# First raw version of a three-layer CIN kernel with split-precision matmuls, hand-written semaphores and a software-pipelined loop over 64 token blocks

A Trainium2 kernel in raw Bass, reviewed for correctness before it was run.

## The reference

~~~python
import numpy as np
import jax
import jax.numpy as jnp
def _softmax(x, axis=-1):
    return jax.nn.softmax(x, axis=axis)
def _gelu(x):
    return jax.nn.gelu(x, approximate=True)
def _silu(x):
    return jax.nn.silu(x)
def _sigmoid(x):
    return jax.nn.sigmoid(x)
def _layernorm(x, axis=-1, eps=1e-05):
    m = jnp.mean(x, axis=axis, keepdims=True)
    v = jnp.var(x, axis=axis, keepdims=True)
    return (x - m) / jnp.sqrt(v + eps)
def _scatter_add(tgt, idx, src, axis=0):
    return tgt.at[idx].add(src)
def _segment_sum(src, seg, n):
    return jax.ops.segment_sum(src, seg, n)
kernel_name = 'mk_rec_standalone_d1_rec_r8_8570af'
def setup_inputs(seed: int=0):
    np.random.seed(seed)
    _w = jnp.asarray
    def _rec_inputs():
        import jax
        import jax.numpy as jnp
        _rk = jax.random.key(seed)
        r_x = -0.000611745 + 1.00059 * jax.random.normal(jax.random.fold_in(_rk, 1), (512, 39, 32), jnp.float32)
        return r_x
    r_x = _rec_inputs()
    def _L0_rec_setup():
        import jax, jax.numpy as jnp
        import numpy as np
        LAYER_SIZE = [200, 200, 200]
        SPLIT_HALF = True
        key = jax.random.key(seed)
        ks = jax.random.split(key, 8)
        B, F0, D = (256, 39, 32)
        field_nums = [F0]
        for i, s in enumerate(LAYER_SIZE):
            field_nums.append(s // 2 if SPLIT_HALF and i != len(LAYER_SIZE) - 1 else s)
        inp = {'x': jax.random.normal(ks[0], (B, F0, D), dtype=jnp.float32)}
        for i, s in enumerate(LAYER_SIZE):
            fan_in = field_nums[i] * F0
            scale = float(np.sqrt(6.0 / (fan_in + s)))
            inp[f'W{i}'] = jax.random.uniform(ks[1 + i], (fan_in, s), dtype=jnp.float32, minval=-scale, maxval=scale)
            inp[f'b{i}'] = jnp.zeros((s,), dtype=jnp.float32)
        return inp
    _L0_rec_all = _L0_rec_setup()
    _L0_rec_in = {k: v for k, v in _L0_rec_all.items() if k in ('W0', 'W1', 'W2', 'b0', 'b1', 'b2')}
    del _L0_rec_all
    return {'r_x': r_x, 'L0_rec_W0': _L0_rec_in['W0'], 'L0_rec_W1': _L0_rec_in['W1'], 'L0_rec_W2': _L0_rec_in['W2'], 'L0_rec_b0': _L0_rec_in['b0'], 'L0_rec_b1': _L0_rec_in['b1'], 'L0_rec_b2': _L0_rec_in['b2']}
def reference(r_x, L0_rec_W0, L0_rec_W1, L0_rec_W2, L0_rec_b0, L0_rec_b1, L0_rec_b2):
    import jax
    import jax.numpy as jnp
    def _L0_rec_ref(x, W0, W1, W2, b0, b1, b2):
        import jax, jax.numpy as jnp
        import numpy as np
        LAYER_SIZE = [200, 200, 200]
        SPLIT_HALF = True
        Ws = [W0, W1, W2]
        bs = [b0, b1, b2]
        B, F0, D = x.shape
        hidden = x
        finals = []
        n_layers = len(LAYER_SIZE)
        for i in range(n_layers):
            z = jnp.einsum('bmd,bnd->bmnd', x, hidden).reshape(B, -1, D)
            cur = jnp.einsum('bcd,co->bod', z, Ws[i]) + bs[i][None, :, None]
            cur = jax.nn.relu(cur)
            if SPLIT_HALF and i != n_layers - 1:
                half = LAYER_SIZE[i] // 2
                hidden, direct = (cur[:, :half, :], cur[:, half:, :])
            else:
                direct = cur
                hidden = cur
            finals.append(direct)
        result = jnp.concatenate(finals, axis=1)
        return jnp.sum(result, axis=-1)
    y = _L0_rec_ref(r_x, L0_rec_W0, L0_rec_W1, L0_rec_W2, L0_rec_b0, L0_rec_b1, L0_rec_b2)
    return y
_drawn_inputs = setup_inputs
def setup_inputs(seed=0):
    import zlib
    import numpy as np
    out = dict(_drawn_inputs(seed))
    spreads = {'L0_rec_b0': (0.0, 0.1), 'L0_rec_b1': (0.0, 0.1), 'L0_rec_b2': (0.0, 0.1)}
    factors = {}
    for name, (base, spread) in spreads.items():
        noise = np.random.default_rng([zlib.crc32(name.encode()), seed]).standard_normal(out[name].shape)
        drawn = base * np.exp(spread * noise) if base else spread * noise
        out[name] = jnp.asarray(drawn.astype(out[name].dtype))
    for name, factor in factors.items():
        out[name] = (out[name] * factor).astype(out[name].dtype)
    return out
~~~

## The kernel

A first version; none has passed the check yet.

The kernel computes three compressed-interaction layers over 64 blocks of 256 tokens. VectorE forms products of field pairs, and TensorE multiplies them with weights held as float32r high and low parts, so that several fast passes come close to fp32. Layer 0 uses symmetry to cover only 20 cyclic shifts, packed three per chunk, and carries its bias through a row of ones. Layers 1 and 2 pack 100 hidden rows into 31 chunks of 128 partitions. All five queues run as software pipelines ordered by semaphores, and weight staging borrows the memory of `xb` and `z` before the main loop.

~~~python
from contextlib import ExitStack
import concourse.bass as bass
from concourse import mybir
F32 = mybir.dt.float32
F32R = mybir.dt.float32r
ALU = mybir.AluOpType
ACT = mybir.ActivationFunctionType
P = 128
B, F, D = 512, 39, 32
O = 200
HID = 100
T = 256
TILES = T // P
BT = T // D
BLOCKS = B * D // T
TOK = B * D
SHIFTS = 3
L0_ONES = SHIFTS * F
L0_ROWS = L0_ONES + 1
L0_PAIRS = (F + 1) // 2
L0_CHUNKS = -(-L0_PAIRS // SHIFTS)
XROWS = F + SHIFTS * L0_CHUNKS - 1
MAIN = 96
TAIL = HID - MAIN
CHUNKS = 31
GROUP = 8
GROUPS = 4
TAIL_M = 7
TAIL_CHUNKS = -(-F // TAIL_M)
ONES_ROW = MAIN + TAIL_M * TAIL
BIAS_CHUNK = GROUP * (GROUPS - 1)
BATCH = 4
L0_BATCHES = [(0, 4, False), (4, 3, False)]
L12_BATCHES = [(c, min(BATCH, CHUNKS - c), c == 0) for c in range(0, CHUNKS, BATCH)]
BATCHES = {0: L0_BATCHES, 1: L12_BATCHES, 2: L12_BATCHES}
SPLITS = {l: sum(not w for _, _, w in BATCHES[l]) for l in BATCHES}
WHOLE_CHUNKS = 4
L12_SPLIT = CHUNKS - WHOLE_CHUNKS
RING = 4
PER_BLOCK = SPLITS[0] + SPLITS[1] + SPLITS[2]
DIRECT = {0: (HID, O), 1: (HID, O), 2: (0, O)}
OUT_AT = {0: 0, 1: HID, 2: 2 * HID}
OUT_COLS = 4 * HID
def split_number(layer, blk, k):
    if layer == 0:
        return k if isinstance(blk, int) and blk == 0 else SPLITS[0] + PER_BLOCK * (blk - 1) + SPLITS[1] + k
    if layer == 1:
        return SPLITS[0] + PER_BLOCK * blk + k
    last = isinstance(blk, int) and blk == BLOCKS - 1
    return SPLITS[0] + PER_BLOCK * blk + SPLITS[1] + (0 if last else SPLITS[0]) + k
def ring_slot(layer, blk, k, depth):
    assert PER_BLOCK % depth == 0
    if layer == 0:
        first = 0 if isinstance(blk, int) and blk == 0 else SPLITS[0] + SPLITS[1]
        return (first + k) % depth
    if layer == 1:
        return (SPLITS[0] + k) % depth
    return split_number(2, blk if isinstance(blk, int) else 0, k) % depth
def whole_number(layer, blk):
    return 2 * blk + layer - 1
def transpose_number(layer, blk):
    return 2 * blk + layer
def cin_kernel(nc, r_x, W0, W1, W2, b0, b1, b2, out):
    x, w0 = r_x.tensor, W0.tensor
    xt = nc.dram_tensor("x_by_field", [XROWS, TOK], F32)
    w0c = nc.dram_tensor("w0_columns_again", [F, 2 * F, O], F32)
    w0r = nc.dram_tensor("w0_rows_again", [2 * F, F, O], F32)
    xt_t, w0c_t, w0r_t = xt.ap().tensor, w0c.ap().tensor, w0r.ap().tensor
    with ExitStack() as ctx:
        def sb(name, shape, dt=F32):
            return ctx.enter_context(nc.sbuf_tensor(name, shape, dt))
        def bank(name):
            return ctx.enter_context(nc.psum_tensor(name, [P, 512], F32))
        def sem(name):
            return ctx.enter_context(nc.semaphore(name))
        w_split = {l: sb(f"w_split{l}", [P, n, 2 * O], F32R) for l, n in ((0, L0_CHUNKS), (1, L12_SPLIT), (2, L12_SPLIT))}
        w_whole = {l: sb(f"w_whole{l}", [P, WHOLE_CHUNKS, O]) for l in (1, 2)}
        xb = sb("xb", [P, CHUNKS, T])
        staged = xb[:, :, :].rearrange("p c t -> p (c t)")
        x_left = sb("x_left", [P, T])
        x_right = sb("x_right", [P, L0_CHUNKS, T])
        hid = {1: sb("hid1", [P, GROUPS, T]), 2: sb("hid2", [P, GROUPS, T])}
        z = sb("z", [P, 2, BATCH * T])
        z_whole = sb("z_whole", [P, BATCH * T])
        z_high = [sb(f"z_high{i}", [P, BATCH * T], F32R) for i in range(RING)]
        z_low = [sb(f"z_low{i}", [P, BATCH * T], F32R) for i in range(RING)]
        s = {l: sb(f"s{l}", [P, TILES, O]) for l in range(3)}
        ident = sb("ident", [P, P])
        group_b = sb("group_b", [P, TILES, BT])
        o_row = {0: sb("o_row0", [BT, HID]), 2: sb("o_row12", [BT, OUT_COLS - HID])}
        acc = {l: [bank(f"acc{l}{t}") for t in range(TILES)] for l in range(3)}
        turned = bank("turned")
        summed = bank("summed")
        xt_done = sem("xt_done")
        w0_again = [sem("w0c_done"), sem("w0r_done")]
        pairs_in = sem("pairs_in")
        xb_in = [sem(f"xb_in{g}") for g in range(GROUPS)]
        XB_COUNT = [32] * (GROUPS - 1) + [16 + 16 * TAIL_CHUNKS]
        w_in = {l: sem(f"w_in{l}") for l in range(3)}
        w_whole_in = sem("w_whole_in")
        cleared = sem("cleared")
        wz = sem("wz")
        pair_sum = sem("pair_sum")
        w_high_done = sem("w_high_done")
        w_low_done = sem("w_low_done")
        ones_set = sem("ones_set")
        ones_l0 = sem("ones_l0")
        ones_hid = sem("ones_hid")
        consts = sem("consts")
        consts_step = sem("consts_step")
        product = sem("product")
        whole = sem("whole")
        high = sem("high")
        low = sem("low")
        slots_freed = sem("slots_freed")
        whole_used = sem("whole_used")
        tile0 = [sem(f"tile0_{l}") for l in range(3)]
        second_half = [sem(f"second_half{l}") for l in range(3)]
        s_in = [sem(f"s_in{l}") for l in range(3)]
        relu_done = [sem(f"relu{l}") for l in range(3)]
        turned_in = sem("turned_in")
        hid_in = {1: sem("hid1_in"), 2: sem("hid2_in")}
        tail_in = {1: sem("tail1_in"), 2: sem("tail2_in")}
        direct_summed = [sem(f"direct_summed{l}") for l in range(3)]
        o_in = {0: sem("o0_in"), 2: sem("o12_in")}
        o_out = {0: sem("o0_out"), 2: sem("o12_out")}
        block = ctx.enter_context(nc.Block())
        Q_AT = L12_SPLIT * O
        def stage(n):
            return staged[:, 0:n * O].rearrange("p (c o) -> p c o", o=O)
        pair_w = z[:, :, :].rearrange("p a b -> p (a b)")[:, 0:L0_CHUNKS * O].rearrange("p (c o) -> p c o", o=O)
        pair_w2 = staged[:, Q_AT:Q_AT + L0_CHUNKS * O].rearrange("p (c o) -> p c o", o=O)
        @block.sync
        def _(sp):
            def turn_x(blk):
                src = [[D, F], [F * D, BT], [1, D]]
                dst = [[TOK, F], [D, BT], [1, D]]
                n2 = XROWS - F
                sp.dma_start(bass.AP(xt_t, blk * T, dst), bass.AP(x, blk * (BT * F * D), src)).then_inc(xt_done, 16)
                sp.dma_start(bass.AP(xt_t, blk * T + F * TOK, [[TOK, n2]] + dst[1:]),
                             bass.AP(x, blk * (BT * F * D), [[D, n2]] + src[1:])).then_inc(xt_done, 16)
            def load_pairs(blk):
                for k in range(SHIFTS):
                    at = slice(k * F, (k + 1) * F)
                    sp.dma_start(x_left[at, :], bass.AP(xt_t, blk * T, [[TOK, F], [1, T]])).then_inc(pairs_in, 16)
                    sp.dma_start(x_right[at, :, :],
                                 bass.AP(xt_t, blk * T + k * TOK, [[TOK, F], [SHIFTS * TOK, L0_CHUNKS], [1, T]]))\
                      .then_inc(pairs_in, 16)
            def load_xb(blk, g):
                n = min(GROUP, CHUNKS - GROUP * g)
                sp.dma_start(xb[0:MAIN, GROUP * g:GROUP * g + n, :],
                             bass.AP(xt_t, blk * T + GROUP * g * TOK, [[0, MAIN], [TOK, n], [1, T]])).then_inc(xb_in[g], 16)
                if g < GROUPS - 1:
                    sp.dma_start(xb[MAIN:P, GROUP * g:GROUP * g + n, :],
                                 bass.AP(xt_t, blk * T + CHUNKS * TOK, [[0, P - MAIN], [TOK, n], [1, T]])).then_inc(xb_in[g], 16)
                else:
                    for i in range(TAIL_CHUNKS):
                        nj = min(TAIL_M, F - TAIL_M * i)
                        sp.dma_start(xb[MAIN:MAIN + TAIL * nj, BIAS_CHUNK + i, :],
                                     bass.AP(xt_t, blk * T + TAIL_M * i * TOK, [[TOK, nj], [0, TAIL], [1, T]])).then_inc(xb_in[g], 16)
            def load_w(l, w, bias):
                wt, k = w.tensor, HID * O
                st = stage(L12_SPLIT)
                c0 = WHOLE_CHUNKS
                sp.dma_start(w_whole[l][0:MAIN, :, :], bass.AP(wt, 0, [[O, MAIN], [k, c0], [1, O]])).then_inc(w_whole_in, 16)
                sp.dma_start(w_whole[l][MAIN:P, :, :],
                             bass.AP(wt, CHUNKS * k, [[O, P - MAIN], [k, c0], [1, O]])).then_inc(w_whole_in, 16)
                sp.dma_start(st[0:MAIN, :, :], bass.AP(wt, c0 * k, [[O, MAIN], [k, L12_SPLIT], [1, O]])).then_inc(w_in[l], 16)
                for g in range(GROUPS - 1):
                    a = c0 if g == 0 else GROUP * g
                    n = GROUP * (g + 1) - a
                    sp.dma_start(st[MAIN:P, a - c0:a - c0 + n, :],
                                 bass.AP(wt, (CHUNKS + a % GROUP) * k + 32 * g * O, [[O, P - MAIN], [k, n], [1, O]]))\
                      .then_inc(w_in[l], 16)
                b_at = BIAS_CHUNK - c0
                for j in range(TAIL_M):
                    n = len(range(j, F, TAIL_M))
                    at = MAIN + TAIL * j
                    sp.dma_start(st[at:at + TAIL, b_at:b_at + n, :],
                                 bass.AP(wt, j * k + MAIN * O, [[O, TAIL], [TAIL_M * k, n], [1, O]])).then_inc(w_in[l], 16)
                sp.dma_start(st[ONES_ROW:ONES_ROW + 1, b_at, :], bass.AP(bias.tensor, 0, [[O, 1], [1, O]])).then_inc(w_in[l], 16)
            turn_x(0)
            n2 = XROWS - F
            sp.dma_start(bass.AP(w0c_t, 0, [[2 * F * O, F], [1, F * O]]), bass.AP(w0, 0, [[F * O, F], [1, F * O]])).then_inc(w0_again[0], 16)
            sp.dma_start(bass.AP(w0c_t, F * O, [[2 * F * O, F], [1, n2 * O]]), bass.AP(w0, 0, [[F * O, F], [1, n2 * O]])).then_inc(w0_again[0], 16)
            sp.dma_start(bass.AP(w0r_t, 0, [[F * O, F], [1, F * O]]), bass.AP(w0, 0, [[F * O, F], [1, F * O]])).then_inc(w0_again[1], 16)
            sp.dma_start(bass.AP(w0r_t, F * F * O, [[F * O, n2], [1, F * O]]), bass.AP(w0, 0, [[F * O, n2], [1, F * O]])).then_inc(w0_again[1], 16)
            sp.wait_ge(xt_done, 32)
            load_pairs(0)
            turn_x(1)
            sp.wait_ge(cleared, 3)
            sp.wait_ge(w0_again[0], 32)
            sp.wait_ge(w0_again[1], 32)
            for k in range(SHIFTS):
                last = len(range(k, L0_PAIRS, SHIFTS))
                at = slice(k * F, (k + 1) * F)
                sp.dma_start(pair_w[at, 0:last, :],
                             bass.AP(w0c_t, k * O, [[(2 * F + 1) * O, F], [SHIFTS * O, last], [1, O]])).then_inc(w_in[0], 16)
                c = 1 if k == 0 else 0
                sp.dma_start(pair_w2[at, c:last, :],
                             bass.AP(w0r_t, (k + SHIFTS * c) * F * O, [[(F + 1) * O, F], [SHIFTS * F * O, last - c], [1, O]]))\
                  .then_inc(w_in[0], 16)
            sp.dma_start(pair_w[L0_ONES:L0_ROWS, 0, :], bass.AP(b0.tensor, 0, [[O, 1], [1, O]])).then_inc(w_in[0], 16)
            load_w(1, W1, b1)
            sp.wait_ge(w_low_done, 2)
            sp.wait_ge(wz, 1)
            load_w(2, W2, b2)
            sp.wait_ge(xt_done, 64)
            turn_x(2)
            sp.wait_ge(product, SPLITS[0])
            load_pairs(1)
            sp.wait_ge(ones_set, 1)
            for g in range(GROUPS):
                load_xb(0, g)
            def loads(n, pairs, turn):
                sp.wait_ge(xt_done, 32 * (n + 3) if turn else 32 * BLOCKS)
                if turn:
                    turn_x(n + 3)
                if pairs:
                    sp.wait_ge(product, split_number(0, n + 1, SPLITS[0] - 1) + 1)
                    load_pairs(n + 2)
                for g in range(GROUPS):
                    sp.wait_ge(product, split_number(2, n, 2 * g) + 1)
                    load_xb(n + 1, g)
            with sp.Fori(0, BLOCKS - 3) as n:
                loads(n, True, True)
            loads(BLOCKS - 3, True, False)
            loads(BLOCKS - 2, False, False)
        @block.gpsimd
        def _(pool):
            pool.sem_inc(slots_freed, RING)
            nc.gpsimd.memset(ident[:, :], 0.0).then_inc(consts_step, 1)
            nc.gpsimd.memset(group_b[:, :, :], 1.0).then_inc(consts_step, 1)
            pool.wait_ge(consts_step, 2)
            nc.gpsimd.affine_select(out=ident[:, :], in_=ident[:, :], compare_op=ALU.not_equal, fill=1.0,
                                    base=0, pattern=[[-1, P]], channel_multiplier=1).then_inc(consts, 1)
            nc.gpsimd.affine_select(out=group_b[:, :, :], in_=group_b[:, :, :], compare_op=ALU.is_ge, fill=0.0,
                                    base=0, pattern=[[P, TILES], [-D, BT]], channel_multiplier=1).then_inc(consts_step, 1)
            pool.wait_ge(consts_step, 3)
            nc.gpsimd.affine_select(out=group_b[:, :, :], in_=group_b[:, :, :], compare_op=ALU.is_ge, fill=0.0,
                                    base=D - 1, pattern=[[-P, TILES], [D, BT]], channel_multiplier=-1).then_inc(consts, 1)
            def tail(layer, blk):
                h = hid[layer]
                pool.wait_ge(hid_in[layer], 3 * blk + 2)
                for j in range(1, TAIL_M):
                    pool.dma_start(h[MAIN + TAIL * j:MAIN + TAIL * (j + 1), GROUPS - 1, :], h[MAIN:MAIN + TAIL, GROUPS - 1, :])\
                        .then_inc(tail_in[layer], 16)
            def send(l, blk):
                pool.wait_ge(o_in[l], blk + 1)
                c0 = OUT_AT[0] if l == 0 else OUT_AT[1]
                c1 = OUT_AT[1] if l == 0 else OUT_COLS
                pool.dma_start(bass.AP(out.tensor, blk * (BT * OUT_COLS) + c0, [[OUT_COLS, BT], [1, c1 - c0]]), o_row[l][:, :])\
                    .then_inc(o_out[l], 16)
            tail(1, 0)
            send(0, 0)
            with pool.Fori(0, BLOCKS - 1) as n:
                tail(2, n)
                tail(1, n + 1)
                send(0, n + 1)
                send(2, n)
            tail(2, BLOCKS - 1)
            send(2, BLOCKS - 1)
            pool.wait_ge(o_out[0], 16 * BLOCKS)
            pool.wait_ge(o_out[2], 16 * BLOCKS)
        @block.vector
        def _(dve):
            def zeros():
                tail_chunks = stage(L12_SPLIT)[MAIN:P, BIAS_CHUNK - WHOLE_CHUNKS:L12_SPLIT, :]
                return nc.vector.memset(tail_chunks, 0.0)
            nc.vector.memset(pair_w, 0.0).then_inc(cleared, 1)
            nc.vector.memset(pair_w2, 0.0).then_inc(cleared, 1)
            zeros().then_inc(cleared, 1)
            def low_w(l, st, rows=P):
                dve.wait_ge(w_high_done, l + 1)
                hi = w_split[l][0:rows, :, 0:O].bitcast(F32)
                nc.vector.tensor_tensor(w_split[l][0:rows, :, O:2 * O], st, hi, ALU.subtract).then_inc(w_low_done, 1)
            dve.wait_ge(w_in[0], 16 * 7)
            nc.vector.tensor_tensor(pair_w[0:L0_ROWS, :, :], pair_w[0:L0_ROWS, :, :], pair_w2[0:L0_ROWS, :, :], ALU.add)\
              .then_inc(pair_sum, 1)
            low_w(0, pair_w[0:L0_ROWS, :, :], L0_ROWS)
            def products(layer, blk, b):
                c0, n, is_whole = BATCHES[layer][b]
                if layer == 0:
                    if b == 0:
                        dve.wait_ge(pairs_in, 96 * (blk + 1))
                    left = x_left[0:L0_ROWS, :].unsqueeze(1).to_broadcast([L0_ROWS, n, T])
                    right = x_right[0:L0_ROWS, c0:c0 + n, :]
                    rows = L0_ROWS
                else:
                    g = c0 // GROUP
                    if c0 == 0:
                        dve.wait_ge(hid_in[layer], 3 * blk + 1)
                    if c0 == GROUP:
                        dve.wait_ge(hid_in[layer], 3 * blk + 3)
                    if c0 == GROUP * (GROUPS - 1):
                        dve.wait_ge(tail_in[layer], 16 * (TAIL_M - 1) * (blk + 1))
                    if layer == 1 and c0 % GROUP == 0:
                        dve.wait_ge(xb_in[g], XB_COUNT[g] * (blk + 1))
                    left = hid[layer][:, g, :].unsqueeze(1).to_broadcast([P, n, T])
                    right = xb[:, c0:c0 + n, :]
                    rows = P
                if is_whole:
                    dve.wait_ge(whole_used, whole_number(layer, blk))
                    dst = z_whole[0:rows, 0:n * T].rearrange("p (c t) -> p c t", t=T)
                    nc.vector.tensor_tensor(dst, left, right, ALU.mult).then_inc(whole, 1)
                else:
                    k = b - (layer > 0)
                    dst = z[0:rows, ring_slot(layer, blk, k, 2), 0:n * T].rearrange("p (c t) -> p c t", t=T)
                    nc.vector.tensor_tensor(dst, left, right, ALU.mult).then_inc(product, 1)
            def lows(layer, blk, b):
                c0, n, _ = BATCHES[layer][b]
                k = b - (layer > 0)
                rows = L0_ROWS if layer == 0 else P
                dve.wait_ge(high, split_number(layer, blk, k) + 1)
                slot = ring_slot(layer, blk, k, RING)
                zz = z[0:rows, ring_slot(layer, blk, k, 2), 0:n * T]
                nc.vector.tensor_tensor(z_low[slot][0:rows, 0:n * T], zz, z_high[slot][0:rows, 0:n * T].bitcast(F32),
                                        ALU.subtract).then_inc(low, 1)
            def sums(layer, blk):
                for t in range(TILES):
                    dve.wait_ge(second_half[layer], TILES * blk + t + 1)
                    mine = s[layer][:, t, :]
                    nc.vector.tensor_tensor(mine, acc[layer][t][:, 0:O], mine, ALU.add).then_inc(s_in[layer], 1)
            nc.vector.memset(x_left[MAIN:P, :], 1.0).then_inc(ones_l0, 1)
            nc.vector.memset(x_right[MAIN:P, :, :], 1.0).then_inc(ones_l0, 1)
            for l in (1, 2):
                nc.vector.memset(hid[l][MAIN:P, GROUPS - 1, :], 1.0).then_inc(ones_hid, 1)
            products(0, 0, 0)
            products(0, 0, 1)
            lows(0, 0, 0)
            lows(0, 0, 1)
            low_w(1, stage(L12_SPLIT))
            dve.wait_ge(w_low_done, 2)
            zeros().then_inc(wz, 1)
            low_w(2, stage(L12_SPLIT))
            dve.wait_ge(w_low_done, 3)
            nc.vector.memset(xb[MAIN:P, BIAS_CHUNK:CHUNKS, :], 1.0).then_inc(ones_set, 1)
            sums(0, 0)
            products(1, 0, 0)
            products(1, 0, 1)
            def step(n, more):
                order = [(1, n, b) for b in range(2, len(L12_BATCHES))]
                if more:
                    order += [(0, n + 1, b) for b in range(len(L0_BATCHES))]
                order += [(2, n, b) for b in range(len(L12_BATCHES))]
                if more:
                    order += [(1, n + 1, 0), (1, n + 1, 1)]
                pending = (1, n, 1)
                for layer, blk, b in order:
                    if (layer, b) == (2, 0):
                        if not more:
                            lows(*pending)
                            pending = None
                        sums(1, n)
                        if more:
                            lows(*pending)
                            pending = None
                    products(layer, blk, b)
                    if pending:
                        lows(*pending)
                        pending = None
                    if not BATCHES[layer][b][2]:
                        pending = (layer, blk, b)
                    if (layer, b) == (2, 1) and more:
                        sums(0, n + 1)
                if not more:
                    lows(*pending)
                sums(2, n)
            with dve.Fori(0, BLOCKS - 1) as n:
                step(n, True)
            step(BLOCKS - 1, False)
        @block.scalar
        def _(act):
            def high_w(l, st, rows=P):
                nc.scalar.activation(w_split[l][0:rows, :, 0:O], st, ACT.Copy).then_inc(w_high_done, 1)
            act.wait_ge(pair_sum, 1)
            high_w(0, pair_w[0:L0_ROWS, :, :], L0_ROWS)
            def highs(layer, blk, b):
                c0, n, _ = BATCHES[layer][b]
                k = b - (layer > 0)
                rows = L0_ROWS if layer == 0 else P
                number = split_number(layer, blk, k)
                slot = ring_slot(layer, blk, k, RING)
                act.wait_ge(slots_freed, number + 1)
                act.wait_ge(product, number + 1)
                nc.scalar.activation(z_high[slot][0:rows, 0:n * T], z[0:rows, ring_slot(layer, blk, k, 2), 0:n * T],
                                     ACT.Copy).then_inc(high, 1)
            def hidden(layer, blk):
                h = hid[layer + 1]
                act.wait_ge(turned_in, transpose_number(layer, blk) + 1)
                nc.scalar.activation(h[0:MAIN, 0, :], turned[0:MAIN, 0:T], ACT.Relu)
                nc.scalar.activation(h[MAIN:P, 0, :], turned[0:P - MAIN, 0:T], ACT.Relu).then_inc(hid_in[layer + 1], 1)
                nc.scalar.activation(h[MAIN:HID, GROUPS - 1, :], turned[MAIN:HID, 0:T], ACT.Relu).then_inc(hid_in[layer + 1], 1)
                for g in range(1, GROUPS - 1):
                    nc.scalar.activation(h[MAIN:P, g, :], turned[32 * g:32 * (g + 1), 0:T], ACT.Relu)
                nc.scalar.activation(h[0:MAIN, 1:GROUPS, :], turned[0:MAIN, 0:T].unsqueeze(1).to_broadcast([MAIN, GROUPS - 1, T]),
                                     ACT.Relu).then_inc(hid_in[layer + 1], 1)
            def second_halves(layer, blk):
                act.wait_ge(direct_summed[layer], blk)
                for t in range(TILES):
                    if t == 0:
                        act.wait_ge(tile0[layer], blk + 1)
                    else:
                        act.wait_ge(slots_freed, RING + split_number(layer, blk, SPLITS[layer] - 1) + 1)
                    nc.scalar.activation(s[layer][:, t, :], acc[layer][t][:, O:2 * O], ACT.Copy).then_inc(second_half[layer], 1)
            def relu(layer, blk):
                act.wait_ge(s_in[layer], TILES * (blk + 1))
                a, b = DIRECT[layer]
                nc.scalar.activation(s[layer][:, :, a:b], s[layer][:, :, a:b], ACT.Relu).then_inc(relu_done[layer], 1)
            def results(l, blk):
                act.wait_ge(direct_summed[l], blk + 1)
                act.wait_ge(o_out[l], 16 * blk)
                c0 = OUT_AT[0] if l == 0 else OUT_AT[1]
                c1 = OUT_AT[1] if l == 0 else OUT_COLS
                nc.scalar.activation(o_row[l][:, :], summed[0:BT, c0:c1], ACT.Copy).then_inc(o_in[l], 1)
            highs(0, 0, 0)
            highs(0, 0, 1)
            act.wait_ge(w_in[1], 16 * 12)
            high_w(1, stage(L12_SPLIT))
            act.wait_ge(w_in[2], 16 * 12)
            high_w(2, stage(L12_SPLIT))
            second_halves(0, 0)
            act.wait_ge(ones_hid, 2)
            hidden(0, 0)
            relu(0, 0)
            highs(1, 0, 1)
            results(0, 0)
            def step(n, more):
                for b in range(2, len(L12_BATCHES)):
                    highs(1, n, b)
                if more:
                    highs(0, n + 1, 0)
                    highs(0, n + 1, 1)
                second_halves(1, n)
                hidden(1, n)
                relu(1, n)
                for b in range(1, len(L12_BATCHES)):
                    highs(2, n, b)
                    if b == 1 and more:
                        second_halves(0, n + 1)
                    if b == 2 and more:
                        hidden(0, n + 1)
                        relu(0, n + 1)
                    if b == 4 and more:
                        results(0, n + 1)
                if more:
                    highs(1, n + 1, 1)
                second_halves(2, n)
                relu(2, n)
                results(2, n)
            with act.Fori(0, BLOCKS - 1) as n:
                step(n, True)
            step(BLOCKS - 1, False)
        @block.tensor
        def _(pe):
            def multiply(layer, blk, b):
                c0, n, is_whole = BATCHES[layer][b]
                chunks = L0_CHUNKS if layer == 0 else CHUNKS
                rows = L0_ROWS if layer == 0 else P
                k = b - (layer > 0)
                if b == 0:
                    pe.wait_ge(s_in[layer], TILES * blk)
                if is_whole:
                    pe.wait_ge(whole, whole_number(layer, blk) + 1)
                else:
                    pe.wait_ge(low, split_number(layer, blk, k) + 1)
                slot = None if is_whole else ring_slot(layer, blk, k, RING)
                for c in range(c0, c0 + n):
                    first, end = c == 0, c == chunks - 1
                    at = (c - c0) * T
                    for t in range(TILES):
                        a = acc[layer][t]
                        tok = slice(at + t * P, at + (t + 1) * P)
                        if is_whole:
                            last = nc.tensor.matmul(a[:, 0:O], z_whole[:, tok], w_whole[layer][:, c, :], start=first, stop=False,
                                                    skip_group_check=True)
                        else:
                            w = w_split[layer][0:rows, c - (WHOLE_CHUNKS if layer else 0), :]
                            nc.tensor.matmul(a[:, 0:2 * O], z_high[slot][0:rows, tok], w, start=first, stop=False,
                                             skip_group_check=True)
                            last = nc.tensor.matmul(a[:, 0:O], z_low[slot][0:rows, tok], w[:, 0:O], start=False, stop=end,
                                                    skip_group_check=True)
                            if end and t == 0:
                                last.then_inc(tile0[layer], 1)
                last.then_inc(whole_used if is_whole else slots_freed, 1)
            def transpose(layer, blk):
                pe.wait_ge(s_in[layer], TILES * (blk + 1))
                tn = transpose_number(layer, blk)
                if layer == 1:
                    pe.wait_ge(hid_in[1], 3 * blk + 3)
                else:
                    pe.wait_ge(hid_in[2], 3 * blk)
                for t in range(TILES):
                    last = nc.tensor.transpose(turned[0:HID, t * P:(t + 1) * P], s[layer][:, t, 0:HID], ident[:, :])
                last.then_inc(turned_in, 1)
            def sum_over_d(layer, blk):
                pe.wait_ge(relu_done[layer], blk + 1)
                if layer == 1:
                    pe.wait_ge(o_in[2], blk)
                    pe.wait_ge(o_in[0], blk + 1)
                if layer == 2:
                    pe.wait_ge(o_in[0], BLOCKS if isinstance(blk, int) else blk + 2)
                a, b = DIRECT[layer]
                at = OUT_AT[layer]
                for t in range(TILES):
                    last = nc.tensor.matmul(summed[0:BT, at:at + b - a], group_b[:, t, :], s[layer][:, t, a:b],
                                            start=(t == 0), stop=(t == TILES - 1), skip_group_check=True)
                last.then_inc(direct_summed[layer], 1)
            pe.wait_ge(w_low_done, 1)
            pe.wait_ge(consts, 2)
            multiply(0, 0, 0)
            multiply(0, 0, 1)
            transpose(0, 0)
            sum_over_d(0, 0)
            pe.wait_ge(w_low_done, 3)
            pe.wait_ge(w_whole_in, 64)
            multiply(1, 0, 0)
            multiply(1, 0, 1)
            def step(n, more):
                for b in range(2, len(L12_BATCHES)):
                    multiply(1, n, b)
                if more:
                    multiply(0, n + 1, 0)
                    multiply(0, n + 1, 1)
                transpose(1, n)
                sum_over_d(1, n)
                for b in range(len(L12_BATCHES)):
                    multiply(2, n, b)
                    if b == 2 and more:
                        transpose(0, n + 1)
                    if b == 3 and more:
                        sum_over_d(0, n + 1)
                if more:
                    multiply(1, n + 1, 0)
                    multiply(1, n + 1, 1)
                sum_over_d(2, n)
            with pe.Fori(0, BLOCKS - 1) as n:
                step(n, True)
            step(BLOCKS - 1, False)
_INS = ["r_x", "L0_rec_W0", "L0_rec_W1", "L0_rec_W2", "L0_rec_b0", "L0_rec_b1", "L0_rec_b2"]
_OUTS = [((B, OUT_COLS), "float32")]
def kernel(**inputs):
    import numpy as _np
    import concourse.bacc as _bacc
    from concourse import mybir as _mybir
    from concourse.bass_utils import run_bass_kernel_spmd as _run
    nc = _bacc.Bacc("TRN2", target_bir_lowering=False, num_devices=1)
    arrays, args = {}, []
    for name in _INS:
        a = _np.ascontiguousarray(inputs[name])
        arrays[f"in_{name}_dram"] = a
        args.append(nc.dram_tensor(f"in_{name}_dram", a.shape, _mybir.dt.from_np(a.dtype), kind="ExternalInput").ap())
    for i, (shape, dtype) in enumerate(_OUTS):
        dt = _mybir.dt.from_np(_np.dtype(dtype))
        args.append(nc.dram_tensor(f"out_{i}_dram", shape, dt, kind="ExternalOutput").ap())
    cin_kernel(nc, *args)
    r = _run(nc, [arrays], core_ids=[0])
    return r.results[0]["out_0_dram"]
~~~

## The check

The check is the build for the chip, then a run in the instruction-level simulator with its race detector on. The run must end, and the outputs must be finite and agree with the reference within bounds. The ways it can end:

A. it passes
B. a data race: two accesses to the same memory (SBUF, PSUM or DRAM) that nothing orders, a PSUM bank conflict among them
C. a semaphore race: a wait that different increments can meet, or an increment or clear that is not ordered with a wait and can change what the wait sees
D. deadlock or hang: instructions wait on each other for ever, whether the build finds the cycle, the simulator stops, or the run times out
E. NaN or inf turns up in an output or on the way
F. wrong values: finite, but they differ from the reference by more than the check allows
G. a read of memory that was never written or still holds another tile's data, or an access out of bounds
H. the build refuses the kernel: no space, an operand or instruction that the hardware rules do not allow, or a check of the builder such as low-precision accumulation
I. the chip stops the program with an error

## The review, before the run

**Least trust: the ones rows of `x_left` and `x_right`.** SP runs `sp.wait_ge(xt_done, 32)` and then `load_pairs(0)`. For k = 2 that loads `at = slice(78, 117)`, so DMAs write partitions 78..116 of both buffers.

VectorE later runs `nc.vector.memset(x_left[MAIN:P, :], 1.0).then_inc(ones_l0, 1)` and the same for `x_right`. These cover partitions 96..127, so 96..116 are written by both sides.

`ones_l0` is incremented twice, and no queue ever waits on it. The only wait on `pairs_in` is inside `products(0, 0, 0)`, after the memsets.

The one link between the two sides is `dve.wait_ge(w_in[0], 16 * 7)`. Those seven DMAs are issued after `load_pairs(0)`, which orders issue only. The Trainium skill's DMA page says that one DMA's completion tells nothing of an earlier one without its own semaphore. The two writes are therefore unordered.

The likely timing is also bad. The memsets follow the W0 copies, the pair sum and `low_w(0)`, so the pairs have probably landed. Fields 18..38 of shift group 2 in block 0 would then become 1.0. The detector should report the overlap before any value is compared.

`products(0, 0, 0)` also reads row 117, which the memset wrote, with no wait between the two instructions that covers the memset. The skill's VectorE page says that a same-engine read after write is not safe without one. Elsewhere the code does wait, as in `dve.wait_ge(w_low_done, 2)` before `zeros()`. `ones_hid` and `ones_set` both have waiters.

**Other places checked**
- SBUF comes to about 204,160 bytes per partition, under roughly 208 KiB. PSUM uses 6 + 2 = 8 banks.
- Staging: `pair_w2` occupies columns 5400..6799 of 7936, clear of the 27 × 200 stage. SP waits for `cleared` 3 before writing it. W2 waits for `w_low_done` 2 and `wz`. `load_xb(0)` waits for `ones_set`.
- DMA counts: `w_in[0]` gets 3·2 + 1 = 7, and `w_in[1]` and `w_in[2]` get 1 + 3 + 7 + 1 = 12. `w_whole_in` gets 64. `pairs_in` gets 96 per block. `xb_in[3]` gets 16 + 96. All match their waits.
- `xt_done`: each `turn_x` after the first is issued only once all earlier counts are in, so no partial sum can satisfy a wait.
- `slots_freed`: Pool adds 4, then PE adds one per split batch. PE's first increment is ordered behind Pool's through `high` and `low`, so no wait is ambiguous.
- Ring: 16 splits per block divide by 2 and by 4. Layer 0 takes slots from 0 in block 0 and from 9 later, in agreement with `split_number`.
- Accumulators: `second_halves` waits for `tile0` or the last `slots_freed`. `sums` waits for `second_half`, and PE waits for `s_in` before restarting. ACT and DVE share each bank, and the wait for `second_half` orders them.
- `turned`: transposes alternate on `hid_in[1]` at 3·blk+3 and `hid_in[2]` at 3·blk.
- `summed`: layer 1 waits for `o_in[2]` and `o_in[0]`, and layer 2 waits for `o_in[0]` at blk+2, or at `BLOCKS` in the last block. Both hold.
- Layer 0 indices: the largest row is 38 + 2 + 18 = 58, below `XROWS` = 59. W0 columns stay within 59. Diagonal weights are added once because `c = 1` for k = 0.
- Apart from the bias row `ONES_ROW`, tail chunk rows that no DMA reaches hold 1.0 against zero weights, so they are finite and harmless.

**Build doubts.** The tail `xb` load pairs a `[28, 256]` destination with a `[7, 4, 256]` source. Element counts agree, but a strict shape check would refuse it. fp32 and float32r matmuls share one accumulation, with `skip_group_check=True`.

A 1%, B 82%, C 2%, D 2%, E 1%, F 3%, G 1%, H 7%, I 1%.

Forecast: B

## The result

The version failed with a data race.

~~~text
RaceCondition: Single-core race (core 0)
READ(x_left) without proper synchronization with prior op WRITE(x_left) which is DVE instruction #6, but this READ is only synchronized with DVE instructions through #4.
Prior Instruction I-380 : DVE Memset out=[dt.float32@x_left_set+24576:[[256, 32], [1, 256]]] mode=Const constant=1065353216  update:S[ones_l0]++1
Current Instruction I-385 : DVE TensorTensor wait:S[pairs_in]>=96 out=[dt.float32@z_set:[[2048, 118], [1, 1024]]] in=[dt.float32@x_left_set:[[256, 118], [0, 4], [1, 256]], dt.float32@x_right_set:[[1792, 118], [1, 1024]]] op=AluOpType.mult  update:S[product]++1
~~~

## The repair

A later version passed the same check. Against the failing version:

~~~diff
--- before.py
+++ after.py
@@ -48,14 +48,14 @@
         return SPLITS[0] + PER_BLOCK * blk + k
     last = isinstance(blk, int) and blk == BLOCKS - 1
     return SPLITS[0] + PER_BLOCK * blk + SPLITS[1] + (0 if last else SPLITS[0]) + k
-def ring_slot(layer, blk, k, depth):
-    assert PER_BLOCK % depth == 0
+def ring_slot(layer, blk, k):
+    assert PER_BLOCK % RING == 0
     if layer == 0:
         first = 0 if isinstance(blk, int) and blk == 0 else SPLITS[0] + SPLITS[1]
-        return (first + k) % depth
+        return (first + k) % RING
     if layer == 1:
-        return (SPLITS[0] + k) % depth
-    return split_number(2, blk if isinstance(blk, int) else 0, k) % depth
+        return (SPLITS[0] + k) % RING
+    return split_number(2, blk if isinstance(blk, int) else 0, k) % RING
 def whole_number(layer, blk):
     return 2 * blk + layer - 1
 def transpose_number(layer, blk):
@@ -80,7 +80,7 @@
         x_left = sb("x_left", [P, T])
         x_right = sb("x_right", [P, L0_CHUNKS, T])
         hid = {1: sb("hid1", [P, GROUPS, T]), 2: sb("hid2", [P, GROUPS, T])}
-        z = sb("z", [P, 2, BATCH * T])
+        z = sb("z", [P, RING, BATCH * T])
         z_whole = sb("z_whole", [P, BATCH * T])
         z_high = [sb(f"z_high{i}", [P, BATCH * T], F32R) for i in range(RING)]
         z_low = [sb(f"z_low{i}", [P, BATCH * T], F32R) for i in range(RING)]
@@ -186,6 +186,7 @@
             sp.dma_start(bass.AP(w0r_t, 0, [[F * O, F], [1, F * O]]), bass.AP(w0, 0, [[F * O, F], [1, F * O]])).then_inc(w0_again[1], 16)
             sp.dma_start(bass.AP(w0r_t, F * F * O, [[F * O, n2], [1, F * O]]), bass.AP(w0, 0, [[F * O, n2], [1, F * O]])).then_inc(w0_again[1], 16)
             sp.wait_ge(xt_done, 32)
+            sp.wait_ge(ones_l0, 2)
             load_pairs(0)
             turn_x(1)
             sp.wait_ge(cleared, 3)
@@ -212,6 +213,18 @@
             sp.wait_ge(ones_set, 1)
             for g in range(GROUPS):
                 load_xb(0, g)
+            def tail(layer, blk):
+                h = hid[layer]
+                sp.wait_ge(hid_in[layer], 3 * blk + 2)
+                for j in range(1, TAIL_M):
+                    sp.dma_start(h[MAIN + TAIL * j:MAIN + TAIL * (j + 1), GROUPS - 1, :], h[MAIN:MAIN + TAIL, GROUPS - 1, :])\
+                        .then_inc(tail_in[layer], 16)
+            def send(l, blk):
+                sp.wait_ge(o_in[l], blk + 1)
+                c0 = OUT_AT[0] if l == 0 else OUT_AT[1]
+                c1 = OUT_AT[1] if l == 0 else OUT_COLS
+                sp.dma_start(bass.AP(out.tensor, blk * (BT * OUT_COLS) + c0, [[OUT_COLS, BT], [1, c1 - c0]]), o_row[l][:, :])\
+                    .then_inc(o_out[l], 16)
             def loads(n, pairs, turn):
                 sp.wait_ge(xt_done, 32 * (n + 3) if turn else 32 * BLOCKS)
                 if turn:
@@ -219,13 +232,25 @@
                 if pairs:
                     sp.wait_ge(product, split_number(0, n + 1, SPLITS[0] - 1) + 1)
                     load_pairs(n + 2)
+                tail(2, n)
                 for g in range(GROUPS):
                     sp.wait_ge(product, split_number(2, n, 2 * g) + 1)
                     load_xb(n + 1, g)
+                    if g == 1:
+                        tail(1, n + 1)
+                    if g == 2:
+                        send(0, n + 1)
+                send(2, n)
+            tail(1, 0)
+            send(0, 0)
             with sp.Fori(0, BLOCKS - 3) as n:
                 loads(n, True, True)
             loads(BLOCKS - 3, True, False)
             loads(BLOCKS - 2, False, False)
+            tail(2, BLOCKS - 1)
+            send(2, BLOCKS - 1)
+            sp.wait_ge(o_out[0], 16 * BLOCKS)
+            sp.wait_ge(o_out[2], 16 * BLOCKS)
         @block.gpsimd
         def _(pool):
             pool.sem_inc(slots_freed, RING)
@@ -239,34 +264,15 @@
             pool.wait_ge(consts_step, 3)
             nc.gpsimd.affine_select(out=group_b[:, :, :], in_=group_b[:, :, :], compare_op=ALU.is_ge, fill=0.0,
                                     base=D - 1, pattern=[[-P, TILES], [D, BT]], channel_multiplier=-1).then_inc(consts, 1)
-            def tail(layer, blk):
-                h = hid[layer]
-                pool.wait_ge(hid_in[layer], 3 * blk + 2)
-                for j in range(1, TAIL_M):
-                    pool.dma_start(h[MAIN + TAIL * j:MAIN + TAIL * (j + 1), GROUPS - 1, :], h[MAIN:MAIN + TAIL, GROUPS - 1, :])\
-                        .then_inc(tail_in[layer], 16)
-            def send(l, blk):
-                pool.wait_ge(o_in[l], blk + 1)
-                c0 = OUT_AT[0] if l == 0 else OUT_AT[1]
-                c1 = OUT_AT[1] if l == 0 else OUT_COLS
-                pool.dma_start(bass.AP(out.tensor, blk * (BT * OUT_COLS) + c0, [[OUT_COLS, BT], [1, c1 - c0]]), o_row[l][:, :])\
-                    .then_inc(o_out[l], 16)
-            tail(1, 0)
-            send(0, 0)
-            with pool.Fori(0, BLOCKS - 1) as n:
-                tail(2, n)
-                tail(1, n + 1)
-                send(0, n + 1)
-                send(2, n)
-            tail(2, BLOCKS - 1)
-            send(2, BLOCKS - 1)
-            pool.wait_ge(o_out[0], 16 * BLOCKS)
-            pool.wait_ge(o_out[2], 16 * BLOCKS)
         @block.vector
         def _(dve):
             def zeros():
                 tail_chunks = stage(L12_SPLIT)[MAIN:P, BIAS_CHUNK - WHOLE_CHUNKS:L12_SPLIT, :]
                 return nc.vector.memset(tail_chunks, 0.0)
+            nc.vector.memset(x_left[MAIN:P, :], 1.0).then_inc(ones_l0, 1)
+            nc.vector.memset(x_right[MAIN:P, :, :], 1.0).then_inc(ones_l0, 1)
+            for l in (1, 2):
+                nc.vector.memset(hid[l][MAIN:P, GROUPS - 1, :], 1.0).then_inc(ones_hid, 1)
             nc.vector.memset(pair_w, 0.0).then_inc(cleared, 1)
             nc.vector.memset(pair_w2, 0.0).then_inc(cleared, 1)
             zeros().then_inc(cleared, 1)
@@ -305,15 +311,17 @@
                     nc.vector.tensor_tensor(dst, left, right, ALU.mult).then_inc(whole, 1)
                 else:
                     k = b - (layer > 0)
-                    dst = z[0:rows, ring_slot(layer, blk, k, 2), 0:n * T].rearrange("p (c t) -> p c t", t=T)
+                    slot = ring_slot(layer, blk, k)
+                    dve.wait_ge(slots_freed, split_number(layer, blk, k) + 1)
+                    dst = z[0:rows, slot, 0:n * T].rearrange("p (c t) -> p c t", t=T)
                     nc.vector.tensor_tensor(dst, left, right, ALU.mult).then_inc(product, 1)
             def lows(layer, blk, b):
                 c0, n, _ = BATCHES[layer][b]
                 k = b - (layer > 0)
                 rows = L0_ROWS if layer == 0 else P
                 dve.wait_ge(high, split_number(layer, blk, k) + 1)
-                slot = ring_slot(layer, blk, k, RING)
-                zz = z[0:rows, ring_slot(layer, blk, k, 2), 0:n * T]
+                slot = ring_slot(layer, blk, k)
+                zz = z[0:rows, slot, 0:n * T]
                 nc.vector.tensor_tensor(z_low[slot][0:rows, 0:n * T], zz, z_high[slot][0:rows, 0:n * T].bitcast(F32),
                                         ALU.subtract).then_inc(low, 1)
             def sums(layer, blk):
@@ -321,10 +329,7 @@
                     dve.wait_ge(second_half[layer], TILES * blk + t + 1)
                     mine = s[layer][:, t, :]
                     nc.vector.tensor_tensor(mine, acc[layer][t][:, 0:O], mine, ALU.add).then_inc(s_in[layer], 1)
-            nc.vector.memset(x_left[MAIN:P, :], 1.0).then_inc(ones_l0, 1)
-            nc.vector.memset(x_right[MAIN:P, :, :], 1.0).then_inc(ones_l0, 1)
-            for l in (1, 2):
-                nc.vector.memset(hid[l][MAIN:P, GROUPS - 1, :], 1.0).then_inc(ones_hid, 1)
+            dve.wait_ge(w_low_done, 1)
             products(0, 0, 0)
             products(0, 0, 1)
             lows(0, 0, 0)
@@ -380,10 +385,10 @@
                 k = b - (layer > 0)
                 rows = L0_ROWS if layer == 0 else P
                 number = split_number(layer, blk, k)
-                slot = ring_slot(layer, blk, k, RING)
+                slot = ring_slot(layer, blk, k)
                 act.wait_ge(slots_freed, number + 1)
                 act.wait_ge(product, number + 1)
-                nc.scalar.activation(z_high[slot][0:rows, 0:n * T], z[0:rows, ring_slot(layer, blk, k, 2), 0:n * T],
+                nc.scalar.activation(z_high[slot][0:rows, 0:n * T], z[0:rows, slot, 0:n * T],
                                      ACT.Copy).then_inc(high, 1)
             def hidden(layer, blk):
                 h = hid[layer + 1]
@@ -464,7 +469,7 @@
                     pe.wait_ge(whole, whole_number(layer, blk) + 1)
                 else:
                     pe.wait_ge(low, split_number(layer, blk, k) + 1)
-                slot = None if is_whole else ring_slot(layer, blk, k, RING)
+                slot = None if is_whole else ring_slot(layer, blk, k)
                 for c in range(c0, c0 + n):
                     first, end = c == 0, c == chunks - 1
                     at = (c - c0) * T
~~~

## Which parts matter

Each of these was run through the same check:

- only the part of the repair at lines 189 to 215 (from `load_pairs(0)`) of the failing version: deadlocked ("DeadlockException: Deadlock detected! / simulate(): machine quiescent with 18 timeline(s) still parked — deadlock: /   core 0 I-306: parked on SemWait { wait: SyncWait { sync_type: semaphore, id: 141, ant_name: Some("hid1_in"), wait_mode: sem_ge_imm, wait_value: Some(2), wait_reg: None }, receive_overhead_ns: 8 }")
- only the part of the repair at lines 242 to 270 (from `def tail(layer, blk):`) of the failing version: failed with a data race ("RaceCondition: Single-core race (core 0) / WRITE(x_left) without proper synchronization with prior op WRITE(x_left) which is DVE instruction #1, but this WRITE is only synchronized with DVE instructions through #0. The current op is SDMA packets on HWDGE queue of SP (qSPDynamicHW) engines 0,1,2,3,4,5,6,7,8,9,10,11,12 (#10 on engine 0). / Prior Instruction I-306 : DVE Memset out=[dt.float32@x_left_set+24576:[[256, 32], [1, 256]]] mode=Const constant=1065353216  update:S[ones_l0]++1")
- the repair without its part at lines 222 to 229 (from `for g in range(GROUPS):`) of the failing version: deadlocked ("DeadlockException: Deadlock detected! / simulate(): machine quiescent with 38 timeline(s) still parked — deadlock: /   core 0 I-1521: parked on SemWait { wait: SyncWait { sync_type: semaphore, id: 96, ant_name: Some("barrier_Pool_Activation_PE_DVE_SP_gather"), wait_mode: sem_ge_imm, wait_value: Some(4), wait_reg: None }, receive_overhead_ns: 8 }")
- the repair without its part at lines 242 to 270 (from `def tail(layer, blk):`) of the failing version: deadlocked ("DeadlockException: Deadlock detected! / simulate(): machine quiescent with 8 timeline(s) still parked — deadlock: /   core 0 I-398: parked on SemWait { wait: SyncWait { sync_type: semaphore, id: 141, ant_name: Some("hid1_in"), wait_mode: sem_ge_imm, wait_value: Some(2), wait_reg: None }, receive_overhead_ns: 8 }")

## Why

**The fault.** The ones rows of `x_left` and `x_right` are set too late, and no wait that covers the memsets stands between setting them and reading them.

VectorE's stream begins with the memsets of `pair_w`, `pair_w2` and `zeros()` (1 to 3), the pair sum (4), the subtract in `low_w(0, ...)` (5), and then `nc.vector.memset(x_left[MAIN:P, :], 1.0).then_inc(ones_l0, 1)` (6). That is the tool's "#6", I-380.

`products(0, 0, 0)` then reads `x_left[0:L0_ROWS, :]`, rows 0 to 117, which overlap the memset in rows 96 to 117.

The figure "#4" comes from `pair_sum`. Instruction 4 increments it, ScalarE waits for it and increments `w_high_done`, and `low_w` waits for that. No wait of VectorE between the memset and the product covers instruction 6. `products` waits only for `pairs_in`, whose DMAs do not depend on the memset, and no queue waits for `ones_l0`.

**A second defect at the same place.** `load_pairs(0)` with k = 2 writes partitions 78 to 116 of both buffers, and the memsets cover 96 to 127. In the failing version the memsets follow `dve.wait_ge(w_in[0], 16 * 7)`.

The six weight DMAs behind that count that span 39 partitions were issued after the pair loads on the same SP queue. The pair loads span 39 partitions too, so by the Trainium skill's DMA page both use the lowest 13 engines. That page also says a semaphore increment lands after all earlier writes of its engine.

So the pairs have landed, and the memset replaces rows 96 to 116 with 1.0 in block 0. This would explain why the tool did not report that write against the DMAs, though no run proves it. A wait for `ones_l0` placed on VectorE before `products` would therefore silence this message and leave block 0 wrong (not run).

**What cures it.** Two moves belong together. The memsets go to the head of VectorE's stream, and their old copies go. SP gains `sp.wait_ge(ones_l0, 2)` before `load_pairs(0)`. The order becomes memset, then load, then `pairs_in`, then product. This cures the values as well as the race.

The partial runs agree:
- **SP's wait without the move.** SP's wait stands before the `w_in[0]` DMAs, and VectorE's wait for `w_in[0]` stands before the memsets, so each waits for the other. The parked `hid1_in` wait for 2 fits Pool's `tail(1, 0)`, which is downstream.
- **The new memsets without SP's wait (the old copies stay in this run).** The x_left DMA is reported against the first new memset, now VectorE's first instruction.
- **The repair without the part that holds the new memsets.** The old copies are deleted too, so `ones_l0` is never incremented and SP never passes its wait.

**What is not part of this fault.** Moving `tail` and `send` from Pool to SP has no bearing on it. The deadlock without SP's calls only shows that the move must be whole: Pool's calls are gone, so nothing feeds `tail_in` or writes the output.

**Not settled.** `dve.wait_ge(w_low_done, 1)` orders the first write of `z` after `low_w(0)` has read `pair_w`, which lies in `z`. It also covers the early memsets, but for those of `x_left` and `x_right` `pairs_in` already does.

The four-slot `z` with `dve.wait_ge(slots_freed, ...)` orders reuse that had no wait of its own. In `step`, `lows(1, n, 1)` reads a slot that `products(1, n, 3)` overwrites next. Whether the check objects to such a write after a read on one engine is not shown. The smallest repair, the move and SP's wait alone, was not run.

## On a chip

Harm is likely: by the DMA page's account of engine choice and strongly ordered increments, the memset lands after the pair loads, so rows 96 to 116 hold 1.0 for block 0 and its outputs come out wrong; this was not run. The reported read itself may be right on the chip, because three other memsets lie between and the skill's VectorE page measured that one intervening instruction removes the stale read.

## The review in hindsight

The letter and the place were right. The deciding step was to look for a waiter of `ones_l0`: "`ones_l0` is incremented twice, and no queue ever waits on it." The sentence on the product's read with "no wait between the two instructions" is the pair the tool reported, though it named only row 117 where the overlap is rows 96 to 117.

The flaw is in the leading argument: "The two writes are therefore unordered." It took the DMA page to say that a later DMA's completion tells nothing of an earlier one. The page's example is of engines the later DMA does not use, and the page says an increment lands after every earlier write of its engine. Both sets of DMAs span 39 partitions on one queue, so both take 13 engines. Counting them would have turned "probably landed" into an expected overwrite, and left the same-engine read as the first thing to be reported.

The ring line checked slot numbers but not what orders the reuse of `z`, nor that `pair_w` lies in `z`. The repair adds a wait for each, but no run shows either to be a fault.

## What to carry to other kernels

For every semaphore that is incremented, look for its waiter: a memset whose semaphore nobody waits for may be ordered with nothing that follows, the next instruction of its own engine included, unless a wait on a later instruction of that engine covers it. Where a fill and a DMA overlap in rows, decide which must come last, and make its queue wait for the other. Before making a DMA's queue wait for a fill, check that the fill does not itself stand behind a DMA that the same queue issues later, because here the wait alone deadlocked.
